# A change to a kernel

A Trainium2 kernel in raw Bass for eight cores. Each change is traced through the code before it is run; then its result is given, and at the end why.

## The inputs

From the reference program:

~~~python
kernel_name = 'mk_prb_d1_jaxref_2048_6394d0'
~~~

The reference program's inputs, by name, type and shape, before any split over the cores:

~~~text
L0_attn_x: float32 [8, 2048, 2048]
L0_attn_Wq: float32 [2048, 2048]
L0_attn_Wk: float32 [2048, 2048]
L0_attn_Wv: float32 [2048, 2048]
L0_attn_Wo: float32 [2048, 2048]
L0_ffn_ln1_w: float32 [2048]
L0_ffn_ln2_w: float32 [2048]
L0_ffn_Wq: float32 [2048, 2048]
L0_ffn_Wk: float32 [2048, 2048]
L0_ffn_Wv: float32 [2048, 2048]
L0_ffn_Wo: float32 [2048, 2048]
L0_ffn_A: float32 [2048, 16]
L0_ffn_B: float32 [16, 8192]
L0_ffn_W_in_base: float32 [8192, 2048]
L0_ffn_W_up_base: float32 [8192, 2048]
L0_ffn_W_down: float32 [2048, 8192]
~~~

## The kernel

This version passes the check below. Parts that the changes do not touch are left out, as marked.

~~~python
import numpy as np
import ml_dtypes
from contextlib import ExitStack
import concourse.bass as bass
import concourse.mybir as mybir
from concourse.bass_utils import run_bass_kernel_spmd
F32 = mybir.dt.float32
BF16 = mybir.dt.bfloat16
U8 = mybir.dt.uint8
AF = mybir.ActivationFunctionType
ALU = mybir.AluOpType
AX = mybir.AxisListType
D = 2048
NT = 2048
H = 16
HD = 128
FF = 8192
NJ = D // 128
NTB = NT // 512
NFC = FF // 128
RSQ_HD = float(1.0 / np.sqrt(HD))
KB = 1024
# ... lines 23 to 27 left out
def host_prep(inputs):
    f = np.float32
    g = {}
    def t_of(key):
        return np.ascontiguousarray(np.asarray(inputs[key], f).T)
    for nm, key in [("wq1t", "L0_attn_Wq"), ("wk1t", "L0_attn_Wk"), ("wo1t", "L0_attn_Wo"),
                    ("wq2t", "L0_ffn_Wq"), ("wk2t", "L0_ffn_Wk"),
                    ("wint", "L0_ffn_W_in_base"), ("wupt", "L0_ffn_W_up_base"),
                    ("wdnt", "L0_ffn_W_down")]:
        g[nm] = _tile_lhsT(t_of(key))
    g["wv1t"] = _tile_lhsT(t_of("L0_attn_Wv"), bm=256)
    g["wo2t"] = _tile_lhsT(np.asarray(inputs["L0_ffn_Wo"], f))
    g["wv2t"] = np.ascontiguousarray(np.asarray(inputs["L0_ffn_Wv"], f).reshape(H, 128, D))
    A = np.asarray(inputs["L0_ffn_A"], f)
    g["a_t"] = np.ascontiguousarray(A.reshape(NJ, 128, 16).transpose(1, 0, 2).reshape(128, NJ * 16))
    b4 = np.zeros((4, 32, FF), f)
    b4[:, 0:16, :] = np.asarray(inputs["L0_ffn_B"], f)
    g["b_t"] = b4.reshape(128, FF)
    g["ln1t"] = np.ascontiguousarray(np.asarray(inputs["L0_ffn_ln1_w"], f).reshape(NJ, 128).T)
    g["ln2t"] = np.ascontiguousarray(np.asarray(inputs["L0_ffn_ln2_w"], f).reshape(NJ, 128).T)
    half = HD // 2
    theta = 10000.0 ** (-np.arange(half, dtype=np.float64) * 2.0 / HD)
    ang = np.arange(NT, dtype=np.float64)[None, :] * theta[:, None]
    g["ropec"] = np.ascontiguousarray(np.concatenate([np.cos(ang), np.cos(ang)], axis=0).astype(f))
# ... lines 52 to 60 stand in the diff
        self.seen = {}
    def wait_ge(self, sem, value):
        if self.seen.get(sem.name, 0) < value:
            self.e.wait_ge(sem, value)
            self.seen[sem.name] = value
def col0(qb, t):
    return max(0, t - 4 * qb) * 128
class Plan:
# ... lines 69 to 71 left out
        self.bank, self.prev, self.user = {}, {}, {}
        self.pj, self.rope, self.vev, self.fold, self.xt = {}, {}, {}, {}, {}
        self.ev2, self.nm = {}, {}
        self.ring, self.at = [5, 6, 7], 0
# ... lines 76 to 95 left out
    def load(self, slot, after=None):
# ... lines 97 to 104 left out
    def take(self, key, bank=None):
        if bank is None:
            bank = self.ring[self.at % len(self.ring)]
            self.at += 1
        self.bank[key] = bank
        self.prev[key] = self.user.get(bank)
        self.user[bank] = key
    def group(self, key):
# ... lines 113 to 115 left out
        for kinds, table in ((("q", "k"), self.rope), (("v",), self.vev), (("woa", "wva"), self.fold),
                             (("wo1",), self.xt), (("q2", "k2"), self.ev2)):
            if kind in kinds:
                table[key] = len(table) + 1
    def first_attention(self):
# ... lines 121 to 130 stand in the diff
            self.load(self.slot[w], key)
        self.steps1 = [([], [], []) for _ in range(self.nt + LAG)]
# ... lines 133 to 167 left out
        self.ring, self.at = list(range(8)), 0
        for ic in range(16):
            for tb in range(1 if ic < 3 else 0, NTB):
                self.group(("wo1", ic, tb))
            self.load(self.slot["wo1", ic], ("wo1", ic, 3))
        for pr in range(8):
            self.take(("vp", pr))
# ... lines 175 to 182 stand in the diff
            out += [(("v", h, pr), j, 0.5) for pr in range(8) for j in range(2 * NJ)]
        return out
    def length(self, key):
        return 2 * NJ if key[0] == "v" else NJ
# ... lines 187 to 259 left out
def ffn_jobs():
    for hf in range(2):
        for ch in range(2):
            for p in range(16):
                yield "gate", hf, ch, p
                yield "up", hf, ch, p
            for ic in range(16):
                yield "down", hf, ch, ic
JOBS = list(ffn_jobs())
PAIR_JOBS = [n for n, job in enumerate(JOBS) if job[0] != "down"]
# ... lines 270 to 283 stand in the diff
    "fw0 fw1 fw2 fs fp sn fv sg gu dn ob ob0 ob1 ob2 ob3 ob4 ob5"
).split()
def build():
    nc = bass.Bass("TRN2", target_bir_lowering=False)
    din = {}
# ... lines 289 to 294 stand in the diff
        ("wo1t", [16, 128, 2048]), ("wq2t", [16, 128, 2048]), ("wk2t", [16, 128, 2048]),
        ("wo2t", [16, 128, 2048]), ("wv2t", [16, 128, 2048]),
        ("wint", [NFC, 128, 2048]), ("wupt", [NFC, 128, 2048]), ("wdnt", [16, 128, 8192]),
        ("a_t", [128, 256]), ("b_t", [128, FF]), ("ln1t", [128, NJ]), ("ln2t", [128, NJ]),
        ("ropec", [128, NT]), ("ropes", [128, NT]),
# ... lines 300 to 305 stand in the diff
    base_sp = nc.dram_tensor("base_sp", [NJ, NTB, 128, 512], F32, kind="Internal").ap()
    th_sp = nc.dram_tensor("th_sp", [16, 1024], F32, kind="Internal").ap()
# ... lines 308 to 313 left out
    plan = Plan()
    tiles, NTL = plan.tiles, plan.nt
    with ExitStack() as ctx:
        NW = 6
        O_XN, O_AO, O_W = 0, 64 * KB, 128 * KB
        O_C = O_W + NW * 4 * KB
        O_A = O_C + 2 * KB
        O_B = O_A + 32 * KB
        TOTAL = O_B + 21 * KB
        start = (nc.sbuf_base + 31) // 32 * 32
        ctx.enter_context(nc.sbuf_tensor("arena", [128, TOTAL], U8))
        def at(name, cols, dt, off, rows=128):
            return nc.alloc_sbuf_tensor_at(name, [rows, cols], dt, offset=start + off)
        XN = [at(f"xn{j}", 2048, BF16, O_XN + j * 4 * KB) for j in range(NJ)]
        AO = [at(f"ao{j}", 2048, BF16, O_AO + j * 4 * KB) for j in range(H)]
        W = [at(f"w{j}", 2048, BF16, O_W + j * 4 * KB) for j in range(NW)]
        c = O_C
        TRI = at("tri", 128, BF16, c)
        ONES = at("ones", 128, BF16, c + 256)
# ... lines 333 to 337 left out
        NEGB = at("negb", H, F32, c + 1920)
        ROPEC = at("ropec_s", 2048, F32, O_A)
        ROPES = at("ropes_s", 2048, F32, O_A + 8 * KB)
        T1 = [at(f"tr{i}", 512, F32, O_A + (16 + 2 * i) * KB) for i in range(2)]
        V = [at(f"v{i}", 2048, BF16, O_A + (20 + 4 * i) * KB) for i in range(3)]
        K1 = [at(f"k{i}", 2048, BF16, O_B + 4 * i * KB) for i in range(2)]
# ... lines 344 to 355 stand in the diff
        WVA = at("wva", 4096, BF16, O_W + 16 * KB)
        AREP = at("arep", 2048, F32, O_A + 24 * KB)
        XT = [at(f"xt{i}", 512, F32, O_B + 2 * i * KB) for i in range(4)]
        RX = [at(f"rx{i}", 512, F32, O_A + (16 + 2 * i) * KB) for i in range(2)]
# ... lines 360 to 386 left out
        ps = [ctx.enter_context(nc.psum_tensor(f"ps{i}", [128, 512], F32)) for i in range(8)]
        S = {n: ctx.enter_context(nc.semaphore(f"s_{n}")) for n in SEMS}
# ... lines 389 to 396 left out
        def blk(tb):
            return slice(tb * 512, (tb + 1) * 512)
        def arm_no(h, qb):
            return 2 * (4 * h + qb)
# ... lines 401 to 408 stand in the diff
        base_at, count_n = {}, [0, 0, 0, 0]
        n_early = n_late = 0
        for key in plan.xt:
# ... lines 412 to 432 left out
        def _(e):
            pe = Once(e)
            def bank_free(key):
                old = plan.prev[key]
# ... lines 437 to 444 stand in the diff
                    pe.wait_ge(S["vev"], 2 * plan.vev[old])
                elif k in ("woa", "wva"):
                    pe.wait_ge(S["fold"], plan.fold[old])
                elif k == "wo1":
                    pe.wait_ge(S["xt"], plan.xt[old])
                elif k == "qk":
                    pe.wait_ge(S["sq"], old[1] + 1)
                elif k == "dn":
                    pe.wait_ge(S["arm"], arm_no(old[1], old[2]) + 1)
                elif k == "sv":
                    pe.wait_ge(S["arm"], arm_no(old[1], old[2]) + 2)
                elif k == "vp":
                    pe.wait_ge(S["vpe"], 2 * old[1] + 2)
                elif k in ("q2", "k2"):
                    pe.wait_ge(S["ev2"], plan.ev2[old])
                elif k == "nm":
                    pe.wait_ge(S["nr"], plan.nm[old])
                elif k == "qk2":
                    pe.wait_ge(S["ex"], old[1] + 1)
                elif k == "sv2":
                    pe.wait_ge(S["mod"], mod_no(old[1], old[2]))
# ... lines 466 to 483 stand in the diff
                    bank_free(key)
# ... lines 485 to 491 stand in the diff
                    h, pr = key[1], key[2]
# ... lines 493 to 499 stand in the diff
                    w = weight(("wo2", key[1]))
                    pe.wait_ge(S["at"], 16)
                    m = e.matmul(ps[b][:, 0:16], w[:, j * 128:(j + 1) * 128], AT[:, j * 16:(j + 1) * 16],
                                 start=j == 0, stop=j == NJ - 1)
                elif kind == "wva":
                    h = key[1]
                    w = weight(("wv2", h))
                    pe.wait_ge(S["fold"], plan.fold["woa", h])
                    m = e.matmul(ps[b][:, j * 16:(j + 1) * 16], w[:, j * 128:(j + 1) * 128],
                                 WOA[:, h * 16:(h + 1) * 16], start=True, stop=True)
                else:
                    ic, tb = key[1], key[2]
                    w = weight(("wo1", ic))
                    pe.wait_ge(S["arm"], arm_no(j, tb) + 2)
                    m = e.matmul(ps[b][:], w[:, j * 128:(j + 1) * 128], AO[j][:, blk(tb)],
                                 start=j == 0, stop=j == H - 1)
                if j == plan.length(key) - 1:
                    m.then_inc(S["pj"], 1)
            def poly_qk(i):
                h, qb, t = tiles[i]
                o = col0(qb, t)
                pe.wait_ge(S["rope"], 3 * max(plan.rope["k", h, t // 4], plan.rope["q", h, qb]))
# ... lines 522 to 524 left out
            def poly_sv(i):
                h, qb, t = tiles[i]
                o = col0(qb, t)
                sv, first, last = plan.bank["sv", h, qb], t == 0, t == 4 * qb + 3
# ... lines 529 to 536 left out
                if first:
                    bank_free(("sv", h, qb))
                e.matmul(ps[sv][:, o:512], V[h % 3][:, t * 128:(t + 1) * 128], s4[:, o:512], start=first, stop=last)
# ... lines 540 to 552 stand in the diff
                if i < NTL:
                    poly_qk(i)
                for key, j in mid:
                    proj(key, j)
# ... lines 557 to 564 left out
            for pr in range(8):
                b = plan.bank["vp", pr]
                bank_free(("vp", pr))
                pe.wait_ge(S["fold"], plan.fold["wva", H - 1])
                for u in range(2):
                    k = 2 * pr + u
                    for jc in range(NJ):
                        pe.wait_ge(S["h1"], jc + 1)
# ... lines 573 to 575 left out
            def proj2(key, j):
# ... lines 577 to 581 left out
                if key[0] == "nm":
                    n = plan.nm[key]
                    pe.wait_ge(S["qsq"], n)
                    e.matmul(ps[b][:], ONES[:], QSQ[(n - 1) % 2][:], start=True, stop=True).then_inc(S["nm"], 1)
# ... lines 586 to 600 left out
            def soft_sv(i):
                h, qb, t = tiles[i]
                o = col0(qb, t)
                sv, first, last = plan.bank["sv2", h, qb], t == 0, t == 4 * qb + 3
# ... lines 605 to 715 left out
                else:
                    pair(n, job)
# ... lines 718 to 743 stand in the diff
                act.wait_ge(S["pj"], plan.pj[key])
                for h in (h0, h0 + 1):
                    if h >= 3:
                        act.wait_ge(S["sv"], plan.last_tile(h - 3) + 1)
                    dst = V[h % 3][:, pr * 256:(pr + 1) * 256].rearrange("p (u c) -> p u c", u=2)
                    e.activation(out=dst, in_=src[:, :, (h - h0) * 128:(h - h0 + 1) * 128],
                                 func=AF.Copy).then_inc(S["vev"], 1)
            def ends(units):
                for key, j in units:
                    if key[0] == "v" and j == 2 * NJ - 1:
                        v_copy(key)
# ... lines 755 to 766 stand in the diff
            def poly_pow(i):
                h, qb, t = tiles[i]
# ... lines 769 to 771 left out
                e.activation(out=S4[i % 5][:, o:512], in_=Z[i % 3][:, o:512], func=AF.Square).then_inc(S["pwa"], 1)
            def poly_rec(h, qb):
                n = arm_no(h, qb)
                act.wait_ge(S["arm"], n + 1)
# ... lines 776 to 789 stand in the diff
                    poly_sq(i)
# ... lines 791 to 800 left out
            for pr in range(8):
                act.wait_ge(S["vp"], pr + 1)
                for u in range(2):
                    e.activation(out=vpv[:, 2 * pr + u, :, 0:16],
                                 in_=ps[plan.bank["vp", pr]][:, u * 256:(u + 1) * 256].rearrange(
                                     "p (h c) -> p h c", h=H), func=AF.Copy).then_inc(S["vpe"], 1)
            def norm_end(h):
                act.wait_ge(S["nfd"], 4 * h + 3)
                e.activation(out=NMX[:, 0:1], in_=NMX[:, 0:1], func=AF.Ln).then_inc(S["nfa"], 1)
                act.wait_ge(S["nfa"], 2 * h + 1)
                e.activation(out=NMX[:, 0:1], in_=NMX[:, 0:1], func=AF.Exp, scale=0.5).then_inc(S["nfa"], 1)
# ... lines 812 to 815 left out
            def soft_exp(i):
# ... lines 817 to 824 left out
                e.activation(out=PT[i % 5][:, o:512], in_=ps[QKB2[i % 3]][:, o:512], func=AF.Exp, scale=RSQ_HD,
                             bias=NEGB[:, h:h + 1]).then_inc(S["ex"], 1)
# ... lines 827 to 848 left out
            act.wait_ge(S["mod"], mod_no(H - 1, 3))
            e.activation(out=MOD[0:16, :], in_=MOD[0:16, :], func=AF.Tanh).then_inc(S["th"], 1)
            def snap(k, which, bank):
                act.wait_ge(S["fp"], 7 * k + "431".index(which) + 1)
                e.activation(out=SN[k % 2][which][:], in_=ps[bank][:], func=AF.Copy).then_inc(S["sn"], 1)
            def silu(dst, src):
                e.activation(out=dst, in_=src, func=AF.Silu).then_inc(S["sg"], 1)
# ... lines 856 to 881 left out
        def _(e):
# ... lines 883 to 922 stand in the diff
                p, t1 = ps[plan.bank[key]], T1[(n - 1) % 2]
                dst = qtile(h) if which == "q" else K1[h % 2]
                dve.wait_ge(S["pj"], plan.pj[key])
                dve.wait_ge(S["rc"], 16)
                dve.wait_ge(S["rs"], 16)
                e.tensor_tensor(out=t1[0:64, :], in0=p[64:128, :], in1=ROPES[64:128, blk(tb)], op=ALU.mult)
                e.tensor_tensor(out=t1[64:128, :], in0=p[0:64, :], in1=ROPES[0:64, blk(tb)],
                                op=ALU.mult).then_inc(S["rope"], 1)
                dve.wait_ge(S["rope"], 3 * n - 2)
                e.tensor_tensor(out=p[:], in0=p[:], in1=ROPEC[:, blk(tb)], op=ALU.mult).then_inc(S["rope"], 1)
# ... lines 933 to 938 stand in the diff
                dve.wait_ge(S["pj"], plan.pj[key])
# ... lines 940 to 945 left out
            def wo1_out(key):
# ... lines 947 to 952 left out
                e.tensor_tensor(out=XT[n][:], in0=ps[plan.bank[key]][:], in1=MREP[:, blk(tb)],
                                op=ALU.subtract).then_inc(S["xt"], 1)
# ... lines 955 to 963 left out
            def poly_pow(i):
# ... lines 965 to 968 left out
                e.tensor_tensor(out=S4[i % 5][:, o:512], in0=Z[i % 3][:, o:512], in1=Z[i % 3][:, o:512],
                                op=ALU.mult).then_inc(S["pwd"], 1)
            def poly_out(h, qb, i):
# ... lines 972 to 974 left out
                e.tensor_scalar_max(out=ARM[:], in0=ps[4][:], scalar1=1e-6).then_inc(S["arm"], 1)
# ... lines 976 to 989 stand in the diff
                    dve.wait_ge(S["p2"], 16)
# ... lines 991 to 999 left out
            for ic in range(16):
# ... lines 1001 to 1003 left out
                dve.wait_ge(S["ln1"], 16)
# ... lines 1005 to 1007 left out
                e.scalar_tensor_tensor(out=XN[ic][:], in0=XN[ic][:], scalar=LN1[:, ic:ic + 1], in1=RSHREP[:],
                                       op0=ALU.mult, op1=ALU.mult).then_inc(S["h1"], 1)
            dve.wait_ge(S["pj"], plan.pj["wo1", 15, 3])
            e.memset(vp32[:, 0:4096], ONES_PAIR).then_inc(S["vpm"], 1)
            def q2_out(key):
                which, h, tb = key
# ... lines 1014 to 1018 left out
                e.tensor_copy(out=dst[h % 2][:, blk(tb)], in_=ps[plan.bank[key]][:]).then_inc(S["ev2"], 1)
            def norm_max(key):
                h, col = key[1], key[2]
                dve.wait_ge(S["nm"], plan.nm[key])
                dve.wait_ge(S["nfd"], 4 * h)
                e.reduce_max(out=NMX[:, col:col + 1], in_=ps[plan.bank[key]][:], axis=AX.X).then_inc(S["nr"], 1)
            def norm_end(h):
# ... lines 1026 to 1030 left out
                e.tensor_tensor(out=NMX[:, 0:1], in0=NMX[:, 0:1], in1=NMX[:, 4:5],
                                op=ALU.mult).then_inc(S["nfd"], 1)
# ... lines 1033 to 1151 left out
            def blocks(n, job):
# ... lines 1153 to 1168 left out
                else:
# ... lines 1170 to 1172 left out
                    e.tensor_tensor(out=g0[:, blk(1)], in0=SG["12"][:], in1=b["12"][:],
                                    op=ALU.mult).then_inc(S["gu"], 1)
                    e.tensor_tensor(out=g1[:, blk(0)], in0=SG["21"][:], in1=b["21"][:],
                                    op=ALU.mult).then_inc(S["gu"], 1)
# ... lines 1177 to 1181 left out
                if kind == "up":
                    dve.wait_ge(S["fv"], f + 4)
                    e.tensor_tensor(out=g0[:, blk(0)], in0=SG["11"][:], in1=sn["4"][:],
                                    op=ALU.mult).then_inc(S["gu"], 1)
# ... lines 1186 to 1188 left out
                if kind == "up":
                    dve.wait_ge(S["fv"], f + 6)
                    e.tensor_tensor(out=g1[:, blk(1)], in0=SG["22"][:], in1=sn["3"][:],
                                    op=ALU.mult).then_inc(S["gu"], 1)
# ... lines 1193 to 1215 left out
        def _(e):
            gp = Once(e)
            def wload(name):
# ... lines 1219 to 1236 stand in the diff
                    wload(name)
            def ends(units):
                for key, j in units:
                    if j == plan.length(key) - 1:
                        freed(key)
            def poly_mask(i):
# ... lines 1243 to 1245 left out
                gp.wait_ge(S["tri"], 16)
                if i % 2 == 0:
                    gp.wait_ge(S["pwa"], i // 2 + 1)
                else:
# ... lines 1250 to 1259 stand in the diff
                if 1 <= i <= NTL:
                    h, qb, t = tiles[i - 1]
# ... lines 1262 to 1267 left out
            gp.wait_ge(S["pj"], plan.pj["wo1", 15, 3])
            e.memset(vp32[:, 4096:8192], ONES_PAIR).then_inc(S["vpz"], 1)
            e.memset(vp32[:, 8192:8256], ONES_PAIR).then_inc(S["vpz"], 1)
            for name in plan.frees["vp", 7]:
                gp.wait_ge(S["vp"], 8)
                wload(name)
            n_sq = 0
            def square(key):
                which, h, tb = key
                src = (Q2 if which == "q2" else K2)[h % 2][:, blk(tb)]
                n = plan.ev2[key]
                for k in range(4):
                    gp.wait_ge(S[f"xd{k}"], count_n[k])
                gp.wait_ge(S["ev2"], n)
                gp.wait_ge(S["nm"], n - 2)
                e.tensor_tensor(out=QSQ[(n - 1) % 2][:], in0=src, in1=src, op=ALU.mult).then_inc(S["qsq"], 1)
            def ends2(units):
                for key, j in units:
                    if key[0] in ("q2", "k2") and j == NJ - 1:
                        square(key)
                        for name in plan.frees.get(key, []):
                            gp.wait_ge(S["pj2"], plan.ev2[key])
                            wload(name)
            def soft_mask(i):
# ... lines 1292 to 1294 left out
                gp.wait_ge(S["ex"], i + 1)
                e.tensor_tensor(out=pt[:, o:o + 128], in0=pt[:, o:o + 128], in1=TRI[:],
                                op=ALU.mult).then_inc(S["msk2"], 1)
            def load_first():
                gp.wait_ge(S["pj2"], ALL2)
                for n in range(NR):
                    for u in range(2):
                        src = din["wint" if JOBS[n][0] == "gate" else "wupt"][2 * JOBS[n][3] + u]
                        e.dma_start(out=R[n][:, u * 2048:(u + 1) * 2048], in_=src).then_inc(S[f"fw{n}"], 16)
# ... lines 1304 to 1314 left out
            def load_b(g):
                if g >= 2:
                    gp.wait_ge(S["fp"], 7 * (4 * (g - 2) + 3))
                gp.wait_ge(S[f"bb{g % 2}"], 16 * (g // 2))
                hg = g % 16
                e.dma_start(out=BB[g % 2][:], in_=din["b_t"][:, hg * 512:(hg + 1) * 512]).then_inc(S[f"bb{g % 2}"], 16)
            def load_job(n):
                kind, hf, ch, p = JOBS[n]
                slot = S[f"fw{n % NR}"]
                if n >= NR:
                    if JOBS[n - NR][0] == "down":
                        gp.wait_ge(S["dn"], 2 * DOWN_NO[n - NR] + 2)
                    else:
                        gp.wait_ge(S["fp"], 7 * (PAIR_NO[n - NR] + 1))
                    gp.wait_ge(slot, raw_done(n) - 32)
                for u in range(2):
                    if kind == "down":
                        src = din["wdnt"][p][:, (2 * ch + u) * 2048:(2 * ch + u + 1) * 2048]
                    else:
                        src = din["wint" if kind == "gate" else "wupt"][32 * ch + 2 * p + u]
                    e.dma_start(out=R[n % NR][:, u * 2048:(u + 1) * 2048], in_=src).then_inc(slot, 16)
            gp.wait_ge(S["mod"], mod_no(H - 1, 3))
            gp.wait_ge(S["sv2"], NTL)
# ... lines 1338 to 1345 left out
                    if g < 32:
                        load_b(g)
# ... lines 1348 to 1394 stand in the diff
                e.dma_start(out=AREP[:], in_=rows_sp[0].partition_broadcast(128)).then_inc(S["p2"], 16)
            def base_out(key):
                n, done = base_at[key]
                sp.wait_ge(S["xt"], plan.xt[key])
# ... lines 1399 to 1409 left out
            def residual_load(n):
# ... lines 1411 to 1414 left out
                e.dma_start(out=RX[r][:], in_=xT[ic * 128:(ic + 1) * 128, blk(tb)]).then_inc(S[f"rx{r}"], 16)
# ... lines 1416 to 1423 left out
            def h2_rows(hf):
# ... lines 1425 to 1430 left out
                for i in range(2):
                    sp.wait_ge(S[f"rh{i}"], 16 * hf)
                    e.dma_start(out=RSH[hf][i][:], in_=rows_sp[2, blk(2 * hf + i)].partition_broadcast(128)).then_inc(
                        S[f"rh{i}"], 16)
            def load_piece(kind, j, hf, dst, sem, before):
                jc = j if kind in ("b11", "b12") else 8 + j
# ... lines 1437 to 1492 left out
            for m in range(128):
                if m == 64:
                    for i in range(2):
# ... lines 1496 to 1498 left out
                        e.dma_start(out=THL[0:16, :], in_=th_sp[:, blk(i)]).then_inc(S["thl"], 16)
# ... lines 1500 to 1512 left out
                            n_second += 1
            for r in range(6):
# ... lines 1515 to 1526 stand in the diff
    return np.stack(outs)
~~~

## The check

Each version is built for the chip and then run in the instruction-level simulator with its race detector on. The run must end, and the outputs must be finite and agree with the reference within bounds. A version can fail by a data race, a semaphore race, a deadlock, NaN or inf, wrong values, a read of memory that it has not written, or a refusal by the build. The simulator fills memory that was never written with NaN and refuses most reads of bytes that still belong to an earlier tile.

## Change 1, to the kernel above

~~~diff
--- before.py
+++ after.py
@@ -52,9 +52,10 @@
     g["ropes"] = np.ascontiguousarray(np.concatenate([np.sin(ang), -np.sin(ang)], axis=0).astype(f))
     i = np.arange(128)
     g["trim"] = (i[:, None] <= i[None, :]).astype(f).astype(ml_dtypes.bfloat16)
+    g["ident"] = np.eye(128, dtype=f).astype(ml_dtypes.bfloat16)
     x = np.asarray(inputs["L0_attn_x"], f)
-    xts = [np.ascontiguousarray(x[c].T) for c in range(x.shape[0])]
-    return g, xts
+    xs = [(np.ascontiguousarray(x[c]), np.ascontiguousarray(x[c].T)) for c in range(x.shape[0])]
+    return g, xs
 class Once:
     def __init__(self, e):
         self.e = e
@@ -121,10 +122,11 @@
         self.frees = {}
         for s in range(4):
             self.load(s)
-        for tb in range(NTB):
-            self.take(("stat1", tb), (0, 2)[tb % 2])
-            self.take(("stat2", tb), (1, 3)[tb % 2])
-            for key in self.first_keys(tb):
+        for what, key in LN_ORDER:
+            if what == "turn":
+                for u in range(2):
+                    self.take(("turn", key, u), 2 * (key % 2) + u)
+            elif what == "first":
                 self.group(key)
         for w, key in ((("q1", 0), ("q", 0, 3)), (("k1", 0), ("k", 0, 3)),
                        (("v1", 0, 0), ("v", 0, 7)), (("v1", 0, 1), ("v", 0, 7))):
@@ -175,8 +177,6 @@
         self.load(4, ("vp", 7))
         self.load(5, ("vp", 7))
     rows_step = 40 * (H - 1) + 4 + 3
-    def first_keys(self, tb):
-        return [("q", 0, tb), ("k", 0, tb), ("v", 0, 2 * tb), ("v", 0, 2 * tb + 1)]
     def fill_first(self, h):
         out = [((w, h, tb), j, 1.0) for w in "qk" for tb in range(NTB) for j in range(NJ)]
         if h % 2 == 0:
@@ -270,14 +270,28 @@
 PAIR_NO = {n: k for k, n in enumerate(PAIR_JOBS)}
 DOWN_NO = {n: k for k, n in enumerate(n for n, job in enumerate(JOBS) if job[0] == "down")}
 NR = 3
-LN_ORDER = [("stats", 0), ("row", 0), ("stats", 1), ("norm", 0), ("load", 2), ("row", 1), ("first", 0),
-            ("stats", 2), ("norm", 1), ("load", 3), ("row", 2), ("first", 1), ("stats", 3), ("norm", 2),
-            ("row", 3), ("first", 2), ("norm", 3), ("first", 3)]
+def layernorm_order():
+    for t in range(NT // 128):
+        yield "norm", t
+        if t:
+            yield from turned(t - 1)
+    yield from turned(NT // 128 - 1)
+def turned(t):
+    yield "turn", t
+    if t % 2 == 0 and t:
+        yield "first", ("v", 0, t // 2 - 1)
+    if t % 4 == 0 and t:
+        yield "first", ("q", 0, t // 4 - 1)
+    if t % 4 == 1 and t > 1:
+        yield "first", ("k", 0, t // 4 - 1)
+    if t == NT // 128 - 1:
+        yield from [("first", ("v", 0, 7)), ("first", ("q", 0, 3)), ("first", ("k", 0, 3))]
+LN_ORDER = list(layernorm_order())
 LAG = 3
 QKB2 = (0, 1, 4)
 SEMS = (
-    "tri ln1 ln2 rc rs at const x00 x01 x02 x03 x10 x11 x12 x13 w0 w1 w2 w3 w4 w5 "
-    "xb xs stat row rowa r0 r1 r2 nx xn xo0 xo1 xo2 xo3 "
+    "tri idn ln1 ln2 rc rs at const x0 x1 x2 x3 x4 x5 w0 w1 w2 w3 w4 w5 "
+    "bn bnv std nrm turn rows rowa r0 r1 r2 xn xo0 xo1 xo2 xo3 "
     "pj rope vev fold qk sq pwa pwd msk sv arm rec p0 p1 p2 arep xt xd0 xd1 xd2 xd3 h1 "
     "vpm vpz vp vpe pj2 ev2 qsq nm nr nfd nfa qk2 ex msk2 sv2 rec2 mod rx0 rx1 rb0 rb1 res "
     "rh0 rh1 xi0 xi1 xp0 xp1 xp2 xp3 xp4 xp5 xp6 xp7 h2 m2z bb0 bb1 th ths thl lin m2 "
@@ -289,6 +303,7 @@
     def dram_in(name, shape, dt=F32):
         din[name] = nc.dram_tensor(name, list(shape), dt, kind="ExternalInput").ap()
         return din[name]
+    xN = dram_in("xn", [NT, D])
     xT = dram_in("xt", [D, NT])
     for n, shape in [
         ("wq1t", [16, 128, 2048]), ("wk1t", [16, 128, 2048]), ("wv1t", [8, 128, 4096]),
@@ -300,6 +315,7 @@
     ]:
         dram_in(n, shape)
     dram_in("trim", [128, 128], BF16)
+    dram_in("ident", [128, 128], BF16)
     outT = nc.dram_tensor("outt", [D, NT], F32, kind="ExternalOutput").ap()
     xn_sp = nc.dram_tensor("xn_sp", [NJ, 128, NT], BF16, kind="Internal").ap()
     rows_sp = nc.dram_tensor("rows_sp", [3, NT], F32, kind="Internal").ap()
@@ -344,12 +360,19 @@
         S4 = [at(f"sa{i}", 512, BF16, O_B + (8 + i) * KB) for i in range(5)]
         Z = [at(f"z{i}", 512, F32, O_B + (13 + 2 * i) * KB) for i in range(3)]
         ARM = at("arm", 512, F32, O_B + 19 * KB)
-        XF = [[at(f"xf{p}{g}", 2048, F32, O_AO + (32 * p + 8 * g) * KB) for g in range(4)] for p in range(2)]
-        RSM = [(at("rsa", 512, F32, O_A + 28 * KB), at("mra", 512, F32, O_A + 30 * KB)),
-               (at("rsb", 512, F32, O_B + 4 * KB), at("mrb", 512, F32, O_B + 6 * KB))]
-        XB = [at(f"xb{i}", 512, BF16, O_B + (13 + i) * KB) for i in range(4)]
-        XS = [at(f"xs{i}", 512, BF16, O_B + (8 + i) * KB) for i in range(4)]
-        TV = [at("tva", 512, F32, O_B + 17 * KB), at("tvb", 512, F32, O_B + 19 * KB)]
+        XF = [at(f"xf{i}", 2048, F32, O_AO + 8 * i * KB) for i in range(6)]
+        XM = [at(f"xm{i}", 2048, BF16, O_AO + (48 + 4 * i) * KB) for i in range(3)]
+        c = O_AO + 60 * KB
+        IDENT = at("ident_s", 128, BF16, c)
+        BNS = [at(f"bns{i}", 24, F32, c + 256 + 96 * i) for i in range(2)]
+        MV = at("mv", 32, F32, c + 448)
+        VE = at("ve", 16, F32, c + 576)
+        NM = at("nm", 16, F32, c + 640)
+        RS = at("rs16", 16, F32, c + 704)
+        NB = at("nb16", 16, F32, c + 768)
+        MR = at("mr16", 16, F32, c + 832)
+        RSH16 = at("rsh16", 16, F32, c + 896)
+        XNALL = at("xnall", 16 * 2048, BF16, O_XN)
         Q0 = at("q0", 2048, BF16, O_W + 5 * 4 * KB)
         RSHREP = at("rshrep", 2048, F32, O_A)
         MREP = at("mrep", 2048, F32, O_A + 8 * KB)
@@ -401,8 +424,10 @@
         def mod_no(h, qb):
             n = 4 * h + qb
             return n + 1 if h == 0 else 4 + 2 * (n - 4) + 2
-        def x_done(tb):
-            return 16 * (tb // 2 + 1)
+        NTT = NT // 128
+        def x_done(t):
+            return 16 * (t // 6 + 1)
+        xnv = XNALL[:].rearrange("p (j t) -> p j t", j=NJ)
         def res_store(ic, tb):
             n = 4 * ic + tb
             return S[f"rb{n % 2}"], 16 * (2 * (n // 2) + 2)
@@ -437,8 +462,8 @@
                 if old is None:
                     return
                 k = old[0]
-                if k in ("stat1", "stat2"):
-                    pe.wait_ge(S["row"], 8 * old[1] + 3)
+                if k == "turn":
+                    pe.wait_ge(S["xn"], 2 * old[1] + old[2] + 1)
                 elif k in ("q", "k"):
                     pe.wait_ge(S["rope"], 3 * plan.rope[old])
                 elif k == "v":
@@ -466,18 +491,16 @@
             def weight(name):
                 pe.wait_ge(S[f"w{plan.slot[name]}"], plan.wval[name])
                 return W[plan.slot[name]]
-            def stats(tb):
-                s1, s2 = plan.bank["stat1", tb], plan.bank["stat2", tb]
-                pe.wait_ge(S["const"], 1)
-                bank_free(("stat1", tb))
-                bank_free(("stat2", tb))
-                for jc in range(NJ):
-                    n = tb * NJ + jc
-                    pe.wait_ge(S["xb"], n + 1)
-                    e.matmul(ps[s1][:], ONES[:], XB[jc % 4][:], start=jc == 0, stop=jc == NJ - 1)
-                    pe.wait_ge(S["xs"], n + 1)
-                    e.matmul(ps[s2][:], ONES[:], XS[jc % 4][:], start=jc == 0,
-                             stop=jc == NJ - 1).then_inc(S["stat"], 1)
+            def turn(t):
+                pe.wait_ge(S["idn"], 16)
+                pe.wait_ge(S["nrm"], t + 1)
+                for u in range(2):
+                    bank_free(("turn", t, u))
+                    p = ps[plan.bank["turn", t, u]][:].bitcast(BF16)
+                    for j in range(8):
+                        m = e.transpose(p[:, j * 128:(j + 1) * 128],
+                                        XM[t % 3][:, (8 * u + j) * 128:(8 * u + j + 1) * 128], IDENT[:])
+                    m.then_inc(S["turn"], 1)
             def proj(key, j):
                 kind, b = key[0], plan.bank[key]
                 if j == 0:
@@ -485,7 +508,7 @@
                 if kind in ("q", "k"):
                     w = weight(plan.weight_of(key))
                     tb = key[2]
-                    pe.wait_ge(S["xn"], tb * NJ + 4 * (j // 4) + 4)
+                    pe.wait_ge(S["xn"], 2 * (4 * tb + 3) + j // 8 + 1)
                     m = e.matmul(ps[b][:], w[:, j * 128:(j + 1) * 128], XN[j][:, blk(tb)],
                                  start=j == 0, stop=j == NJ - 1)
                 elif kind == "v":
@@ -493,7 +516,7 @@
                     u, jc = j // NJ, j % NJ
                     t = 2 * pr + u
                     w = weight(("v1", h // 2, jc // 8))
-                    pe.wait_ge(S["xn"], t // 4 * NJ + 4 * (jc // 4) + 4)
+                    pe.wait_ge(S["xn"], 2 * t + jc // 8 + 1)
                     m = e.matmul(ps[b][:, u * 256:(u + 1) * 256], XN[jc][:, t * 128:(t + 1) * 128],
                                  w[:, (jc % 8) * 256:(jc % 8 + 1) * 256], start=jc == 0, stop=jc == NJ - 1)
                 elif kind == "woa":
@@ -540,13 +563,12 @@
                 if first:
                     bank_free(("dn", h, qb))
                 e.matmul(ps[4][:, o:512], ONES[:], s4[:, o:512], start=first, stop=last).then_inc(S["sv"], 1)
-            for what, tb in LN_ORDER:
-                if what == "stats":
-                    stats(tb)
+            for what, key in LN_ORDER:
+                if what == "turn":
+                    turn(key)
                 elif what == "first":
-                    for key in plan.first_keys(tb):
-                        for j in range(plan.length(key)):
-                            proj(key, j)
+                    for j in range(plan.length(key)):
+                        proj(key, j)
             for i, (pre, mid, post) in enumerate(plan.steps1):
                 for key, j in pre:
                     proj(key, j)
@@ -718,26 +740,30 @@
         @block.scalar
         def _(e):
             act = Once(e)
-            e.dma_start(out=ROPEC[:], in_=din["ropec"]).then_inc(S["rc"], 16)
-            e.dma_start(out=ROPES[:], in_=din["ropes"]).then_inc(S["rs"], 16)
-            def stats(tb):
-                for jc in range(NJ):
-                    n, g, r = tb * NJ + jc, jc // 4, jc % 4
-                    src = XF[tb % 2][g][:, r * 512:(r + 1) * 512]
-                    act.wait_ge(S[f"x{tb % 2}{g}"], x_done(tb))
-                    act.wait_ge(S["stat"], n - 3)
-                    e.activation(out=XB[r][:], in_=src, func=AF.Copy).then_inc(S["xb"], 1)
-                    e.activation(out=XS[r][:], in_=src, func=AF.Square).then_inc(S["xs"], 1)
-            def row(tb):
-                rs, tv = RSM[tb % 2][0], TV[tb % 2]
-                act.wait_ge(S["row"], 8 * tb + 4)
-                e.activation(out=rs[:], in_=rs[:], func=AF.Ln).then_inc(S["rowa"], 1)
-                act.wait_ge(S["rowa"], 4 * tb + 1)
-                e.activation(out=rs[:], in_=rs[:], func=AF.Exp, scale=-0.5).then_inc(S["rowa"], 1)
-                act.wait_ge(S["row"], 8 * tb + 8)
-                e.activation(out=tv[:], in_=tv[:], func=AF.Ln).then_inc(S["rowa"], 1)
-                act.wait_ge(S["rowa"], 4 * tb + 3)
-                e.activation(out=tv[:], in_=tv[:], func=AF.Exp, scale=-0.5).then_inc(S["rowa"], 1)
+            def norm(t):
+                rs = RS[:, t:t + 1]
+                act.wait_ge(S["bnv"], 2 * t + 2)
+                e.activation(out=rs, in_=VE[:, t:t + 1], func=AF.Ln).then_inc(S["std"], 1)
+                act.wait_ge(S["std"], 3 * t + 1)
+                e.activation(out=rs, in_=rs, func=AF.Exp, scale=-0.5).then_inc(S["std"], 1)
+                act.wait_ge(S["std"], 3 * t + 2)
+                e.activation(out=NB[:, t:t + 1], in_=NM[:, t:t + 1], func=AF.Copy, scale=rs).then_inc(S["std"], 1)
+                act.wait_ge(S["std"], 3 * t + 3)
+                act.wait_ge(S[f"x{t % 6}"], x_done(t))
+                act.wait_ge(S["turn"], 2 * (t - 2))
+                e.activation(out=XM[t % 3][:], in_=XF[t % 6][:], func=AF.Identity, scale=rs,
+                             bias=NB[:, t:t + 1]).then_inc(S["nrm"], 1)
+            def turned_copy(t):
+                for u in range(2):
+                    act.wait_ge(S["turn"], 2 * t + u + 1)
+                    p = ps[plan.bank["turn", t, u]][:].bitcast(BF16)
+                    e.activation(out=xnv[:, 8 * u:8 * u + 8, t * 128:(t + 1) * 128],
+                                 in_=p.rearrange("p (j t) -> p j t", j=8), func=AF.Copy).then_inc(S["xn"], 1)
+            def second_std():
+                act.wait_ge(S["rows"], 4)
+                e.activation(out=RSH16[:], in_=RSH16[:], func=AF.Ln).then_inc(S["rowa"], 1)
+                act.wait_ge(S["rowa"], 1)
+                e.activation(out=RSH16[:], in_=RSH16[:], func=AF.Exp, scale=-0.5).then_inc(S["rowa"], 1)
             def v_copy(key):
                 h0, pr = key[1], key[2]
                 src = ps[plan.bank[key]][:].rearrange("p (u c) -> p u c", u=2)
@@ -755,12 +781,9 @@
             def poly_sq(i):
                 h, qb, t = tiles[i]
                 o = col0(qb, t)
-                if i < 3:
-                    for r in range(3):
-                        act.wait_ge(S[f"r{r}"], 64)
-                elif (i - 3) % 2 == 0:
+                if i >= 3 and (i - 3) % 2 == 0:
                     act.wait_ge(S["pwa"], (i - 3) // 2 + 1)
-                else:
+                elif i >= 3:
                     act.wait_ge(S["pwd"], (i - 3) // 2 + 1)
                 act.wait_ge(S["qk"], i + 1)
                 e.activation(out=Z[i % 3][:, o:512], in_=ps[i % 2][:, o:512], func=AF.Square).then_inc(S["sq"], 1)
@@ -776,14 +799,14 @@
                 e.activation(out=ARM[:], in_=ARM[:], func=AF.Ln).then_inc(S["rec"], 1)
                 act.wait_ge(S["rec"], n + 1)
                 e.activation(out=ARM[:], in_=ARM[:], func=AF.Exp, scale=-1.0).then_inc(S["rec"], 1)
-            for what, tb in LN_ORDER:
-                if what == "stats":
-                    stats(tb)
-                elif what == "row":
-                    row(tb)
-                elif what == "first":
-                    for pr in (2 * tb, 2 * tb + 1):
-                        v_copy(("v", 0, pr))
+            for what, key in LN_ORDER:
+                if what == "norm":
+                    norm(key)
+                elif what == "turn":
+                    turned_copy(key)
+                elif key[0] == "v":
+                    v_copy(key)
+            second_std()
             for i, (pre, mid, post) in enumerate(plan.steps1):
                 ends(pre)
                 if i < NTL:
@@ -883,40 +906,25 @@
             dve = Once(e)
             e.memset(ONES[:], 1.0).then_inc(S["const"], 1)
             e.memset(AT[:], 0.0).then_inc(S["const"], 1)
-            def row(tb):
-                rs, mr = RSM[tb % 2]
-                tv = TV[tb % 2]
-                s1, s2 = plan.bank["stat1", tb], plan.bank["stat2", tb]
-                n = 8 * tb
-                dve.wait_ge(S["stat"], NJ * (tb + 1))
-                if tb >= 2:
-                    for r in range(3):
-                        dve.wait_ge(S[f"r{r}"], 16 * (tb - 1))
-                    dve.wait_ge(S["xn"], NJ * (tb - 1))
-                e.tensor_scalar_mul(out=mr[:], in0=ps[s1][:], scalar1=1.0 / D).then_inc(S["row"], 1)
-                dve.wait_ge(S["row"], n + 1)
-                e.tensor_tensor(out=tv[:], in0=mr[:], in1=mr[:], op=ALU.mult).then_inc(S["row"], 1)
-                dve.wait_ge(S["row"], n + 2)
-                e.scalar_tensor_tensor(out=tv[:], in0=ps[s2][:], scalar=1.0 / D, in1=tv[:], op0=ALU.mult,
-                                       op1=ALU.subtract).then_inc(S["row"], 1)
-                dve.wait_ge(S["row"], n + 3)
-                e.tensor_scalar_add(out=rs[:], in0=tv[:], scalar1=1e-5).then_inc(S["row"], 1)
-                dve.wait_ge(S["rowa"], 4 * tb + 2)
-                e.tensor_tensor(out=mr[:], in0=mr[:], in1=rs[:], op=ALU.mult).then_inc(S["row"], 1)
-                e.tensor_tensor(out=tv[:], in0=tv[:], in1=rs[:], op=ALU.mult).then_inc(S["row"], 1)
-                dve.wait_ge(S["row"], n + 6)
-                e.tensor_tensor(out=tv[:], in0=tv[:], in1=rs[:], op=ALU.mult).then_inc(S["row"], 1)
-                dve.wait_ge(S["row"], n + 7)
-                e.tensor_scalar_add(out=tv[:], in0=tv[:], scalar1=1e-6).then_inc(S["row"], 1)
-            def norm(tb):
-                rs = RSM[tb % 2][0]
-                dve.wait_ge(S["rowa"], 4 * tb + 2)
-                dve.wait_ge(S["stat"], NJ * (tb + 1))
-                for jc in range(NJ):
-                    g, r = jc // 4, jc % 4
-                    src = XF[tb % 2][g][:, r * 512:(r + 1) * 512]
-                    dve.wait_ge(S[f"x{tb % 2}{g}"], x_done(tb))
-                    e.tensor_tensor(out=src, in0=src, in1=rs[:], op=ALU.mult).then_inc(S["nx"], 1)
+            def stats(t):
+                x, bns = XF[t % 6], BNS[t % 2]
+                dve.wait_ge(S[f"x{t % 6}"], x_done(t))
+                for q in range(4):
+                    e.bn_stats(out=bns[:, 6 * q:6 * q + 6], in_=x[:, q * 512:(q + 1) * 512]).then_inc(S["bn"], 1)
+                dve.wait_ge(S["bn"], 5 * t + 4)
+                e.bn_aggr(out=MV[:, 2 * t:2 * t + 2], in_=bns[:]).then_inc(S["bn"], 1)
+                dve.wait_ge(S["bn"], 5 * t + 5)
+                e.tensor_scalar_add(out=VE[:, t:t + 1], in0=MV[:, 2 * t + 1:2 * t + 2], scalar1=1e-5).then_inc(S["bnv"], 1)
+                e.tensor_scalar_mul(out=NM[:, t:t + 1], in0=MV[:, 2 * t:2 * t + 1], scalar1=-1.0).then_inc(S["bnv"], 1)
+            def rows():
+                dve.wait_ge(S["std"], 3 * NTT)
+                e.tensor_scalar_mul(out=MR[:], in0=NB[:], scalar1=-1.0).then_inc(S["rows"], 1)
+                e.tensor_tensor(out=RSH16[:], in0=MV[:].rearrange("p (t c) -> p t c", c=2)[:, :, 1], in1=RS[:],
+                                op=ALU.mult).then_inc(S["rows"], 1)
+                dve.wait_ge(S["rows"], 2)
+                e.tensor_tensor(out=RSH16[:], in0=RSH16[:], in1=RS[:], op=ALU.mult).then_inc(S["rows"], 1)
+                dve.wait_ge(S["rows"], 3)
+                e.tensor_scalar_add(out=RSH16[:], in0=RSH16[:], scalar1=1e-6).then_inc(S["rows"], 1)
             def rope(key):
                 which, h, tb = key
                 n = plan.rope[key]
@@ -933,6 +941,9 @@
                 dve.wait_ge(S["rope"], 3 * n - 1)
                 if which == "k" and h >= 2:
                     dve.wait_ge(S["qk"], plan.last_tile(h - 2) + 1)
+                if which == "q" and h == H - 1:
+                    for r in range(3):
+                        dve.wait_ge(S[f"r{r}"], 16)
                 e.tensor_tensor(out=dst[:, blk(tb)], in0=p[:], in1=t1[:], op=ALU.add).then_inc(S["rope"], 1)
             def fold(key):
                 h, p = key[1], ps[plan.bank[key]]
@@ -976,14 +987,13 @@
                 dve.wait_ge(S["rec"], n + 2)
                 e.tensor_tensor(out=AO[h][:, blk(qb)], in0=ps[plan.bank["sv", h, qb]][:], in1=ARM[:],
                                 op=ALU.mult).then_inc(S["arm"], 1)
-            for what, tb in LN_ORDER:
-                if what == "row":
-                    row(tb)
-                elif what == "norm":
-                    norm(tb)
-                elif what == "first":
-                    rope(("q", 0, tb))
-                    rope(("k", 0, tb))
+            stats(0)
+            for what, key in LN_ORDER:
+                if what == "norm" and key + 1 < NTT:
+                    stats(key + 1)
+                elif what == "first" and key[0] != "v":
+                    rope(key)
+            rows()
             for i, (pre, mid, post) in enumerate(plan.steps1):
                 ends(pre)
                 if i == plan.rows_step:
@@ -1219,18 +1229,11 @@
                 slot = plan.slot[name]
                 gp.wait_ge(S[f"w{slot}"], plan.wval[name] - 16)
                 e.dma_start(out=W[slot][:], in_=weight_src(name)).then_inc(S[f"w{slot}"], 16)
-            for s in range(4):
+            for s, x in ((2, 0), (3, 0), (0, 2), (1, 2)):
+                gp.wait_ge(S[f"x{x}"], 16)
                 wload(plan.weights[s])
             gp.wait_ge(S["const"], 2)
             e.dma_start(out=AT[:, 0:256], in_=din["a_t"]).then_inc(S["at"], 16)
-            def norm(tb):
-                mr = RSM[tb % 2][1]
-                gp.wait_ge(S["row"], 8 * tb + 5)
-                for jc in range(NJ):
-                    src = XF[tb % 2][jc // 4][:, (jc % 4) * 512:(jc % 4 + 1) * 512]
-                    gp.wait_ge(S["nx"], tb * NJ + jc + 1)
-                    e.tensor_tensor(out=XN[jc][:, blk(tb)], in0=src, in1=mr[:],
-                                    op=ALU.subtract).then_inc(S["xn"], 1)
             def freed(key):
                 for name in plan.frees.get(key, []):
                     gp.wait_ge(S["pj"], plan.pj[key])
@@ -1250,10 +1253,7 @@
                     gp.wait_ge(S["pwd"], i // 2 + 1)
                 e.tensor_tensor(out=s4[:, o:o + 128], in0=s4[:, o:o + 128], in1=TRI[:],
                                 op=ALU.mult).then_inc(S["msk"], 1)
-            for what, tb in LN_ORDER:
-                if what == "norm":
-                    norm(tb)
-            for key in plan.first_keys(3):
+            for key in (("v", 0, 7), ("q", 0, 3), ("k", 0, 3)):
                 freed(key)
             for i, (pre, mid, post) in enumerate(plan.steps1):
                 ends(pre)
@@ -1348,47 +1348,45 @@
         @block.sync
         def _(e):
             sp = Once(e)
+            def load_x(t):
+                if t >= 6:
+                    sp.wait_ge(S["nrm"], t - 5)
+                    sp.wait_ge(S[f"x{t % 6}"], x_done(t - 6))
+                e.dma_start(out=XF[t % 6][:], in_=xN[t * 128:(t + 1) * 128, :]).then_inc(S[f"x{t % 6}"], 16)
+            load_x(0)
+            e.dma_start(out=IDENT[:], in_=din["ident"]).then_inc(S["idn"], 16)
+            for t in range(1, 5):
+                load_x(t)
+            e.dma_start(out=ROPEC[:], in_=din["ropec"]).then_inc(S["rc"], 16)
+            e.dma_start(out=ROPES[:], in_=din["ropes"]).then_inc(S["rs"], 16)
+            for t in range(5, NTT):
+                load_x(t)
             e.dma_start(out=TRI[:], in_=din["trim"]).then_inc(S["tri"], 16)
             e.dma_start(out=LN1[:], in_=din["ln1t"]).then_inc(S["ln1"], 16)
             e.dma_start(out=LN2[:], in_=din["ln2t"]).then_inc(S["ln2"], 16)
-            def load_x(tb):
-                for g in range(4):
-                    if tb >= 2:
-                        sp.wait_ge(S["xn"], (tb - 2) * NJ + 4 * g + 4)
-                        sp.wait_ge(S[f"x{tb % 2}{g}"], x_done(tb - 2))
-                    e.dma_start(out=XF[tb % 2][g][:].rearrange("p (j t) -> p j t", j=4),
-                                in_=xT[g * 512:(g + 1) * 512, blk(tb)].rearrange("(j p) t -> p j t", p=128)
-                                ).then_inc(S[f"x{tb % 2}{g}"], 16)
-            def rows_out(tb):
-                (rs, mr), tv = RSM[tb % 2], TV[tb % 2]
-                sp.wait_ge(S["r0"], 16 * tb)
-                sp.wait_ge(S["rowa"], 4 * tb + 2)
-                e.dma_start(out=rows_sp[0:1, blk(tb)], in_=rs[0:1, :]).then_inc(S["r0"], 16)
-                sp.wait_ge(S["r1"], 16 * tb)
-                sp.wait_ge(S["row"], 8 * tb + 5)
-                e.dma_start(out=rows_sp[1:2, blk(tb)], in_=mr[0:1, :]).then_inc(S["r1"], 16)
-                sp.wait_ge(S["r2"], 16 * tb)
-                sp.wait_ge(S["rowa"], 4 * tb + 4)
-                e.dma_start(out=rows_sp[2:3, blk(tb)], in_=tv[0:1, :]).then_inc(S["r2"], 16)
+            def rows_out():
+                sp.wait_ge(S["std"], 3 * NTT)
+                e.dma_start(out=rows_sp[0].rearrange("(t p) -> p t", p=128), in_=RS[:],
+                            allow_slow_non_contiguous=True).then_inc(S["r0"], 16)
+                sp.wait_ge(S["rows"], 1)
+                e.dma_start(out=rows_sp[1].rearrange("(t p) -> p t", p=128), in_=MR[:],
+                            allow_slow_non_contiguous=True).then_inc(S["r1"], 16)
+                sp.wait_ge(S["rowa"], 2)
+                e.dma_start(out=rows_sp[2].rearrange("(t p) -> p t", p=128), in_=RSH16[:],
+                            allow_slow_non_contiguous=True).then_inc(S["r2"], 16)
             def xn_out(tb):
+                sp.wait_ge(S["xn"], 8 * (tb + 1))
                 for jc in range(NJ):
                     r = jc % 4
-                    sp.wait_ge(S["xn"], tb * NJ + 4 * (jc // 4) + 4)
                     sp.wait_ge(S[f"xo{r}"], 16 * (4 * tb + jc // 4))
                     e.dma_start(out=xn_sp[jc][:, blk(tb)], in_=XN[jc][:, blk(tb)]).then_inc(S[f"xo{r}"], 16)
-            load_x(0)
-            load_x(1)
-            for what, tb in LN_ORDER:
-                if what == "row":
-                    rows_out(tb)
-                elif what == "norm":
-                    xn_out(tb)
-                elif what == "load":
-                    load_x(tb)
+            for tb in range(NTB):
+                xn_out(tb)
+            rows_out()
             def load_rows():
                 sp.wait_ge(S["rope"], 3 * plan.rope["k", H - 1, 3])
                 for r in range(3):
-                    sp.wait_ge(S[f"r{r}"], 64)
+                    sp.wait_ge(S[f"r{r}"], 16)
                 e.dma_start(out=RSHREP[:], in_=rows_sp[2].partition_broadcast(128)).then_inc(S["p0"], 16)
                 e.dma_start(out=MREP[:], in_=rows_sp[1].partition_broadcast(128)).then_inc(S["p1"], 16)
                 sp.wait_ge(S["sv"], plan.last_tile(14) + 1)
@@ -1515,12 +1513,12 @@
                 sp.wait_ge(S[f"ob{r}"], 16 * 2 * len(range(r, 128, 6)))
     return nc
 def kernel(**inputs):
-    g, xts = host_prep(inputs)
+    g, xs = host_prep(inputs)
     nc = build()
     in_maps = []
     for c in range(8):
         m = dict(g)
-        m["xt"] = xts[c]
+        m["xn"], m["xt"] = xs[c]
         in_maps.append(m)
     res = run_bass_kernel_spmd(nc, in_maps, core_ids=list(range(8)))
     outs = [np.ascontiguousarray(np.asarray(r["outt"], np.float32).T) for r in res.results]
~~~

### Trace

1. Hunks in order.
- host_prep: adds `ident`; returns pairs (x, x.T).
- Plan: LN_ORDER drives `take(("turn", t, u), 2 * (t % 2) + u)` on banks 0-3 and `group` on ring 5,6,7.
- `first_keys` goes; LN_ORDER becomes a generator of 16 token tiles.
- SEMS renamed.
- DRAM inputs `xn`, `ident`.
- SBUF: XF0-5, XM0-2, small tiles at O_AO+60 KB, XNALL over XN; RSM, XB, XS, TV go.
- bank_free, PE `turn`, new xn thresholds.
- ACT `norm`, `turned_copy`, `second_std`; rope loads leave ACT; Z wait on r goes.
- DVE `stats`, `rows`, a wait on r in rope.
- Pool: four weight loads wait on x0/x2; norm goes.
- SP: x, identity, rope loads, xn_out, rows_out; r thresholds 64 to 16.
- kernel(): feeds `xn` and `xt`.

2. Addresses. XF5 ends at O_AO+48 KB, XM2 at 60 KB. From c = 60 KB: IDENT 0-256, BNS 256-448, MV 448-576, VE to 640, NM to 704, RS to 768, NB to 832, MR to 896, RSH16 to 960. All inside the 64 KB AO area and disjoint. TOTAL is unchanged. XNALL's view puts j at a stride of 2048 bf16, which is 4 KB, the spacing of XN[j]. Whether a left-out line reuses `c` or a name such as RS cannot be seen.

3. LN_ORDER by hand: norm 0; norm 1, turn 0; norm 2, turn 1; norm 3, turn 2, v0; norm 4, turn 3; norm 5, turn 4, v1, q0; norm 6, turn 5, k0. Later t=8 gives v3, q1; t=9 k1; t=12 v5, q2; t=13 k2; t=14 v6; t=15 v7, q3, k3. Every v 0-7 and every q, k 0-3 occurs once. The numbers come from `group` in this same order, so pj, rope and vev agree with the engines' loops.

4. Do the x buffers recycle safely? `load_x(6)` waits nrm 1 and x0 ≥ 16; nrm 1 is norm 0's completion, and norm 0 waited bnv 2, which follows the four bn_stats reads of XF0. Load 15 waits nrm 10 (norm 9, also XF3) and x3 ≥ 32. `x_done(15)` is 48, the third load of XF3. No two loads of one slot are in flight, so no partial count can satisfy a wait. Pool's `x0 >= 16` can only be met by load 0, since load 6 is issued after 16 is seen.

5. Statistics. `bn >= 5t+4` covers four partial results, `5t+5` the aggregate; bnv adds two per tile, so `2t+2` matches. 512 columns per bn_stats give 6 values, 24 in BNS. The Trainium skill does not say what operand shape bn_aggr wants; mean and variance from a flat 24-column row of sextets is consistent with the MV reads. VE = var + 1e-5. BNS[t%2] is rewritten after the same queue waited on bn_aggr.

6. ACT `norm`: Ln reads VE, std 3t+1; Exp in place, 3t+2; Copy with `scale=rs` gives NB = -mean·rs, 3t+3; Identity gives x·rs + NB. Each reader waits for its producer, the warning about same-engine read-after-write being met. A [128,1] pointer scale or bias is an allowed ACTIVATE operand by the Trainium skill's ScalarE page. XM[t%3] reuse: `turn >= 2(t-2)` equals turn t-3 finished, the last reader of that slot. Right at t=3 (2) and t=15 (26).

7. PE `turn`: does the PSUM layout hold? A bank of 512 fp32 bitcast to bf16 has 1024 columns, eight 128-wide transposes, bf16 in and out. The Trainium skill's PSUM page says a 2-byte transpose pairs elements into words, with even aligned runs landing right; 128-wide runs at offsets of 256 bytes meet that. Nothing accumulates there. The increment on the eighth stands for all, as matmuls complete in program order. Orientation: XM block [tokens, d] becomes [d, tokens], and column j·128 of bank u goes to xnv[8u+j] at t·128. Correct.

8. Bank reuse. Turn t, u waits `2*old+u+1` with old = t-2: for t=2, u=0, xn ≥ 1, for u=1, xn ≥ 2. ACT writes xn in that order. PE and ACT work on different banks meanwhile. Who takes 0-3 next? qk and sv, through the same prev chain where the printed branch `if k == "turn"` answers; the takes themselves are left out.

9. Readers of XN. q at tb: XN[j] over tiles 4tb..4tb+3 needs xn `2*(4tb+3) + j//8 + 1`; tb=0 gives 7 then 8, tb=3 gives 31 then 32. v at t needs 2t+1 or 2t+2. Maximum is 32, equal to the total. xn_out waits 8(tb+1): 8, 16, 24, 32. A left-out wait on the old total of 64 cannot be ruled out, but no printed one remains.

10. Can the queues lock? ACT copies turn t-1 after norm t; PE needs nrm t, already issued. DVE runs stats(t+1) before the ropes of that turn; stats(6) needs load 6, hence nrm 1, long past. DVE's rope q0 stands behind stats(6) and ahead of stats(7); q0 needs only xn 8 and weights, and PE reaches it after turn 4 and v1. v groups sit in ring banks: v0 5, v1 6, q0 7, k0 5, ... v7 6, q3 7, k3 5; k3's previous user is v6, copied by ACT earlier. SP puts rope loads before load 5, so rc and rs do not depend on compute. `second_std` waits rows 4, DVE reaches rows after rope k3; PE k3 needs nothing from `second_std`. No cycle.

11. Removed waits. `const` for ONES is gone on PE: the first use is in poly_sv. poly_qk waits `rope`, incremented by DVE instructions that follow the ONES memset in DVE's strict FIFO queue, so it is ordered. The Z wait on r guarded TV, which no longer exists; K1, S4, Z and ARM have no early tenant now.

12. AO over the small tiles. AO[15] covers RS, MR and RSH16, which rows_out DMAs read. DVE waits `r0..r2 >= 16` in rope for q, h=15, before any poly_out of head 15. IDENT's last reader, turn 15, precedes. AO[0] over XF0: ACT's norm 12 is ordered through the later rec chain.

13. Row values: RS = rstd, MR = mean·rstd, RSH16 = (var·rs² + 1e-6)^-0.5, as before. `(t p) -> p t` gives [128,16] against a [128,16] tile; each DMA is 2048 four-byte elements, 128 per engine over 16 engines, below 65,535. The keyword `allow_slow_non_contiguous` is taken on trust. Each r semaphore now gets 16, and both printed waits ask 16.

14. Semaphores: one added (idn), x from eight to six, and ten others to eleven, so the count stays equal. `gp` waits pj for v7, q3, k3 in group order before the reload.

15. Weighing: no fault was found. The riskiest new access is ACT's overwriting of AO[15]'s neighbours by way of small tiles read by late DMAs; `dve.wait_ge(S[f"r{r}"], 16)` closes it. Residual risk lies in builder refusals (bn_aggr shape, the DMA keyword) and left-out names. The forecast is a pass.

Verdict before the run: it passes the check (chance of passing: 80 in 100).

### Result

The version read memory that it had not written, or went out of bounds.

~~~text
RuntimeError: Attempt to read data for sbuf tensor xn0_43 (id: 7) accessed memory that's potentially conflicting with
  - xnall_126 (line 342, 
~~~

## Trying a fix

The message, cut after "(line 342, ", says that a read through tensor `xn0_43` met bytes that belong to `xnall_126`. Change 1 added `XNALL = at("xnall", ...)` at `O_XN`, over the separately allocated `XN[j]`. `turned_copy` writes through `xnv`, a view of XNALL, so those bytes belong to `xnall`; `proj` and `xn_out` then read them through `XN[j]`. Step 2's arithmetic of equal addresses holds, but ownership goes with the allocated tensor. Line 342 counts to the `return` inside `at`, so it singles out no tile. The repair must give writer and readers one allocation. Making `XN[j]` slices of XNALL does so for all readers and keeps the one copy over eight blocks. The transposes' PSUM bitcasts are already views of their own tensor; no other printed place shows this slip.

~~~diff
--- before.py
+++ after.py
@@ -341,5 +341,6 @@
         def at(name, cols, dt, off, rows=128):
             return nc.alloc_sbuf_tensor_at(name, [rows, cols], dt, offset=start + off)
-        XN = [at(f"xn{j}", 2048, BF16, O_XN + j * 4 * KB) for j in range(NJ)]
+        XNALL = at("xnall", 16 * 2048, BF16, O_XN)
+        XN = [XNALL[:, j * 2048:(j + 1) * 2048] for j in range(NJ)]
         AO = [at(f"ao{j}", 2048, BF16, O_AO + j * 4 * KB) for j in range(H)]
         W = [at(f"w{j}", 2048, BF16, O_W + j * 4 * KB) for j in range(NW)]
@@ -373,5 +374,4 @@
         MR = at("mr16", 16, F32, c + 832)
         RSH16 = at("rsh16", 16, F32, c + 896)
-        XNALL = at("xnall", 16 * 2048, BF16, O_XN)
         Q0 = at("q0", 2048, BF16, O_W + 5 * 4 * KB)
         RSHREP = at("rshrep", 2048, F32, O_A)
~~~

Every printed write and read of the XN bytes in this phase now goes through `xnall`, at unchanged addresses and waits, and no space or count moves. The new risk is that a left-out line needs `XN[j]` to be a tensor rather than a slice of one, or overlays part of the area while the rest is read. The first fault may also have hidden one in the later row DMAs or head 15. A pass is likelier than not. Chance of passing: 77 in 100.

The patched version passed the check.

The pass confirms that one allocation for writer and readers satisfies the check, and that the left-out uses of `XN[j]` accept slices. The program does what it did before, at the same addresses and in the same order, so the patch only quiets a check on ownership; it gives up nothing of the change. It does not show that a chip would have failed without the patch, and the patched version was not run on a chip.

## Why change 1 failed

The deciding rule is the check's own: it "refuses most reads of bytes that still belong to an earlier tile", and the run shows that it counts two allocations at equal addresses as two owners. Before the change Pool wrote `out=XN[jc][:, blk(tb)]`, the same tensor that the readers used, and that protected these lines. The `xn` waits already order write before read. By the code a chip would read the intended bytes.

The trace in hindsight. Step 2 stopped short. It noted, truly, that "XNALL's view puts j at a stride of 2048 bf16, which is 4 KB, the spacing of XN[j]", and took equal addresses as enough. Step 9 counted the `xn` thresholds for the readers without asking which tensor the bytes had been written through. The printed code showed it: the two `at(...)` lines, `xnv = XNALL[:].rearrange(...)` on the writer's side, and the `XN` reads in `proj` and `xn_out`.

Step 15 was wrong to find no fault and to leave the residual risk to builder refusals and left-out names: the fault stood in printed lines. It also laid the overwriting of the small tiles at AO[15] to ACT, though the printed writer, `e.tensor_tensor(out=AO[h][:, blk(qb)]`, is a DVE instruction.

To carry over. When a change adds a second tensor over bytes another tensor holds, list for each read the name under which those bytes were last written; matching addresses and semaphores do not satisfy a checker that tracks ownership by tensor.
